# A change to a kernel

A Trainium2 kernel in raw Bass. Each change is traced through the code before it is run; then its result is given, and at the end why.

## The inputs

From the reference program:

~~~python
kernel_name = 'mk_adj_preln_d1_adj_r2_e262c9'
_drawn_inputs = setup_inputs
def setup_inputs(seed: int=0):
    np.random.seed(seed)
    _w = jnp.asarray
    def _rec_inputs():
        import jax
        import jax.numpy as jnp
        _gk = jax.random.key(seed)
        x = -0.0002422 + 1 * jax.random.normal(jax.random.fold_in(_gk, 1), (64, 128, 512), jnp.float32)
        _w = (1.0 + jnp.arange(128, dtype=jnp.float32)) ** (-0.5)
        _w = _w / _w.mean()
        _pij = jnp.clip(0.03125 * _w[:, None] * _w[None, :], 0.0, 1.0)
        _a = jax.random.uniform(jax.random.fold_in(_gk, 2), (64, 128, 128)) < _pij
        adj = _a.astype(jnp.int32)
        return (x, adj)
    x, adj = _rec_inputs()
    def _L0_gnn_setup():
        import jax, jax.numpy as jnp
        import numpy as np
        IN_DIM = 512
        OUT_DIM = 512
        BATCH = 128
        NUM_OBJS = 100
        key = jax.random.key(seed)
        k1, k2, k3, k4, k5 = jax.random.split(key, 5)
        stdv = 1.0 / np.sqrt(OUT_DIM)
        feature = jax.random.normal(k1, (BATCH, NUM_OBJS, IN_DIM), dtype=jnp.float32)
        graph = jax.random.randint(k2, (BATCH, NUM_OBJS, NUM_OBJS), 0, 2, dtype=jnp.int32)
        weight = jax.random.uniform(k3, (IN_DIM, OUT_DIM), dtype=jnp.float32, minval=-stdv, maxval=stdv)
        wq = jax.random.uniform(k4, (IN_DIM, OUT_DIM), dtype=jnp.float32, minval=-stdv, maxval=stdv)
        wk = jax.random.uniform(k5, (IN_DIM, OUT_DIM), dtype=jnp.float32, minval=-stdv, maxval=stdv)
        return {'feature': feature, 'graph': graph, 'weight': weight, 'wq': wq, 'wk': wk}
    _L0_gnn_all = _L0_gnn_setup()
    _L0_gnn_in = {k: v for k, v in _L0_gnn_all.items() if k in ('weight', 'wq', 'wk')}
    del _L0_gnn_all
    return {'x': x, 'adj': adj, 'L0_gnn_weight': _L0_gnn_in['weight'], 'L0_gnn_wq': _L0_gnn_in['wq'], 'L0_gnn_wk': _L0_gnn_in['wk']}
def setup_inputs(seed=0):
    import zlib
    import numpy as np
    out = dict(_drawn_inputs(seed))
    spreads = {}
    factors = {}
    for name, (base, spread) in spreads.items():
        noise = np.random.default_rng([zlib.crc32(name.encode()), seed]).standard_normal(out[name].shape)
        drawn = base * np.exp(spread * noise) if base else spread * noise
        out[name] = jnp.asarray(drawn.astype(out[name].dtype))
    for name, factor in factors.items():
        out[name] = (out[name] * factor).astype(out[name].dtype)
    return out
~~~

## The kernel

This version passes the check below. Parts that the changes do not touch are left out, as marked.

~~~python
import concourse.bass as bass
from concourse import mybir
from contextlib import ExitStack
def graph_attention_kernel(nc, x, adj, weight, wq, wk, out):
    F32, F16, BF16, I32 = mybir.dt.float32, mybir.dt.float16, mybir.dt.bfloat16, mybir.dt.int32
    ALU = mybir.AluOpType
    ACT = mybir.ActivationFunctionType
    AX = mybir.AxisListType
    B, N, D = x.shape
    K = D // N
    GB = 4
    G = B // GB
    HG, HD, HK = GB // 2, D // 2, K // 2
    UNROLL = 4
    LAST = G - 1
    FIRST = 2
# ... lines 17 to 23 stand in the diff
    H_SCALE = 2.0 ** 10
    W_TOP = 2.0 ** 13
    T_SCALE = 2.0 ** 15 / (H_SCALE * D * W_TOP)
    P_SCALE = 2.0 ** 14
    EXP_MASK = 0x7F800000
    INV_BITS = float(0x7F000000)
    assert N == 128 and D == 512 and B % GB == 0 and TURNS > 1 and len(REST) >= 2 and LAST % 2
    def later(g):
        return not (isinstance(g, int) and g == 0)
# ... lines 33 to 53 left out
    with ctx:
        def sb(name, shape, dt):
            return ctx.enter_context(nc.sbuf_tensor(name, shape, dt))
        def pb(name, shape, dt):
            return ctx.enter_context(nc.psum_tensor(name, shape, dt))
        def sem(name):
            return ctx.enter_context(nc.semaphore(name))
# ... lines 61 to 66 left out
        hn_hi = sb("hn_hi", [N, 2, 2 * GB, D], F16)
        hn_lo = sb("hn_lo", [N, 2, 2 * GB, D], F16)
        hT_hi = sb("hT_hi", [N, 2, 2 * GB, K, N], F16)
        hT_lo = sb("hT_lo", [N, 2, 2 * GB, K, N], F16)
        tT_hi = sb("tT_hi", [N, K, GB, N], F16)
        tT_lo = sb("tT_lo", [N, K, GB, N], F16)
        v_hi = sb("v_hi", [N, GB, D], F16)
        v_lo = sb("v_lo", [N, GB, D], F16)
        spare = sb("spare", [N, 4, HG, HD], F32)
        last_out, last_p32 = s32[:, 0].rearrange("p a b -> p (a b)"), s32[:, 1].rearrange("p a (b n) -> p (a b) n", n=N)
        p5_t, p5_v, c22_t, c22_v = (spare[:, k].rearrange("p a b -> p (a b)") for k in range(4))
        w_sb = sb("w_sb", [N, K, D], F32)
        wt32 = sb("wt32", [N, 4, HK, HD], F32)
        w_hi = sb("w_hi", [N, K, D], F16)
        w_lo = sb("w_lo", [N, K, D], F16)
        m_hi = sb("m_hi", [N, K, D], F16)
        m_lo = sb("m_lo", [N, K, D], F16)
        wt_hi = sb("wt_hi", [N, 4, HK, HD], F16)
        wt_lo = sb("wt_lo", [N, 4, HK, HD], F16)
        mt_hi = sb("mt_hi", [N, 4, HK, HD], F16)
        mt_lo = sb("mt_lo", [N, 4, HK, HD], F16)
        wq_sb = hn_hi[:, 1].rearrange("p a d -> p (a d)").bitcast(F32).rearrange("p (k d) -> p k d", k=K)
# ... lines 89 to 106 stand in the diff
        raw_stats = sb("raw_stats", [N, GB, 6], F32)
        mean_var = sb("mean_var", [N, GB, 2], F32)
        eps = sb("eps", [N, GB], F32)
        minus_one = sb("minus_one", [N, GB], F32)
        minus_half = sb("minus_half", [N, GB], F32)
        h_scale = sb("h_scale", [N, GB], F32)
        inv_std = sb("inv_std", [N, GB], F32)
        var_eps = sb("var_eps", [N, GB], F32)
# ... lines 115 to 120 stand in the diff
        exps = sb("exps", [N, GB, N], F32)
        row_sum = sb("row_sum", [N, GB], F32)
        row_sum_s = sb("row_sum_s", [N, GB], F32)
# ... lines 124 to 126 left out
        bank = [pb(f"bank{k}", [N, D], F32) for k in range(7)]
        s_bank = pb("s_bank", [N, GB, N], F32)
        s_flat = s_bank[:].rearrange("p b n -> p (b n)")
        TA, TB, TE, VA, VB, VE, FREE = range(7)
        M_BANK = [bank[k][:] for k in range(K)]
        def t_bank(g):
            return [bank[k][:] for k in (TB, TE, FREE, TA)] if g == 1 else M_BANK
        def v_bank(g):
            return [bank[k][:] for k in ((TB, TE, TA, FREE) if g == 1 else (VB, VE, FREE, TA))]
# ... lines 136 to 142 left out
        wT_bank = [bank[k][:].rearrange("p (k n) -> p k n", k=K) for k in (VB, VE, VA, TE)]
        top_bank = bank[FREE]
# ... lines 145 to 148 left out
        w_loaded = [sem(f"w_loaded{k}") for k in range(2)]
        wq_loaded = [sem(f"wq_loaded{r}") for r in range(K)]
        wk_loaded = [sem(f"wk_loaded{r}") for r in range(K)]
        ident_zeroed = sem("ident_zeroed")
        alpha_zeroed = sem("alpha_zeroed")
        consts_made = sem("consts_made")
        ident_made = sem("ident_made")
        top_step = sem("top_step")
        top_filled = sem("top_filled")
        w_maxed = sem("w_maxed")
        scale_step = sem("scale_step")
        w_hi_made = sem("w_hi_made")
        w_split = sem("w_split")
        wt_summed = sem("wt_summed")
        wt_hi_made = sem("wt_hi_made")
        wt_split = sem("wt_split")
# ... lines 165 to 170 stand in the diff
        m_hi_made = sem("m_hi_made")
        m_split = sem("m_split")
        mt_summed = sem("mt_summed")
        mt_hi_made = sem("mt_hi_made")
        mt_split = sem("mt_split")
        whole_v = sem("whole_v")
# ... lines 177 to 193 left out
        meanvar_made = sem("meanvar_made")
        ln_step = sem("ln_step")
        rstd_made = sem("rstd_made")
        h_made = sem("h_made")
        h_hi_made = sem("h_hi_made")
        h_split = sem("h_split")
# ... lines 200 to 206 stand in the diff
        maskT_landed = [sem(f"maskT_landed{s}") for s in range(2)]
        scores_filled = sem("scores_filled")
        max_found = sem("max_found")
# ... lines 210 to 222 left out
        def _(sp):
# ... lines 224 to 227 left out
            def transpose_mask(g):
                s = g % 2
                sp.wait_ge(mask_made, g + 1)
# ... lines 231 to 243 stand in the diff
            def transpose_h(g):
                if g >= 2:
                    sp.wait_ge(scores_filled, g - 1)
                sp.wait_ge(h_hi_made, GB * (g + 1))
                transpose_part(hT_hi, hn_hi, g % 2, 0, hT_landed)
                sp.wait_ge(h_split, GB * (g + 1))
                transpose_part(hT_lo, hn_lo, g % 2, 0, hT_landed)
            def transpose_sums(g):
                sp.wait_ge(s_hi_made, sums(g, 4))
                transpose_part(hT_hi, hn_hi, g % 2, GB, sT_landed)
                sp.wait_ge(s_split, sums(g, 4))
                transpose_part(hT_lo, hn_lo, g % 2, GB, sT_landed)
# ... lines 256 to 272 left out
            for r in (0, 2):
                sp.dma_start(wk_sb[:, r], wk[r * N:(r + 1) * N, :]).then_inc(wk_loaded[r], 16)
            for r in range(K):
                sp.dma_start(wq_sb[:, r], wq[r * N:(r + 1) * N, :]).then_inc(wq_loaded[r], 16)
            for b in (0, HG):
                sp.dma_start(x_sb[:, 0, b:b + HG], x_dram[:, b:b + HG, :]).then_inc(x0_loaded[b // HG], 16)
            for k in (0, HK):
                sp.dma_start(w_sb[:, k:k + HK], weight.rearrange("(k p) d -> p k d", p=N)[:, k:k + HK]).then_inc(w_loaded[k // HK], 16)
            load_adj(0)
# ... lines 282 to 290 stand in the diff
            transpose_mask(1)
            load_adj(3)
            sp.wait_ge(mt_summed, 4)
# ... lines 294 to 306 left out
        def _(pool):
            nc.gpsimd.memset(ident[:], 0.0).then_inc(ident_zeroed, 1)
            nc.gpsimd.memset(eps[:], EPS).then_inc(consts_made, 1)
            nc.gpsimd.memset(minus_one[:], -1.0).then_inc(consts_made, 1)
            nc.gpsimd.memset(minus_half[:], -0.5).then_inc(consts_made, 1)
            nc.gpsimd.memset(h_scale[:], H_SCALE).then_inc(consts_made, 1)
            nc.gpsimd.memset(ones[:], 1.0).then_inc(consts_made, 1)
# ... lines 314 to 340 stand in the diff
                nc.gpsimd.tensor_tensor(hn_lo[:, s, b], h[:, b], hn_hi[:, s, b], ALU.subtract).then_inc(h_split, 1)
            def quadrant(p, q):
                return h[:, HG * p:HG * (p + 1), HD * q:HD * (q + 1)]
            def sum_s1(g):
                pool.wait_ge(h_made, GB * g + GB)
                nc.gpsimd.tensor_tensor(s32[:, S1], quadrant(1, 0), quadrant(1, 1), ALU.add).then_inc(s_made, 1)
            def sum_s3(g):
                nc.gpsimd.tensor_tensor(s32[:, S3], quadrant(0, 0), quadrant(1, 0), ALU.subtract).then_inc(s_made, 1)
            def sum_s2(g):
                pool.wait_ge(s_made, sums(g, 1))
                nc.gpsimd.tensor_tensor(s32[:, S2], s32[:, S1], quadrant(0, 0), ALU.subtract).then_inc(s_made, 1)
            def sum_s4(g):
                pool.wait_ge(s_made, sums(g, 3))
                nc.gpsimd.tensor_tensor(s32[:, S4], quadrant(0, 1), s32[:, S2], ALU.subtract).then_inc(s_made, 1)
            def lo_of_sum(g, s, n, f):
                pool.wait_ge(s_hi_made, sums(g, n + 1))
                low = hn_lo[:, s, GB + f].rearrange("p (b d) -> p b d", b=HG)
                high = hn_hi[:, s, GB + f].rearrange("p (b d) -> p b d", b=HG)
                nc.gpsimd.tensor_tensor(low, s32[:, f], high, ALU.subtract).then_inc(s_split, 1)
# ... lines 360 to 370 left out
                    lo_of_sum(g, s, n, f)
            def period(g, j):
                layernorm_scales(g + 2)
# ... lines 374 to 391 stand in the diff
            pool.wait_ge(m_copied, K)
            nc.gpsimd.tensor_tensor(mt32[:, T1], m32[:, 0:HK, HD:], m32[:, 0:HK, :HD], ALU.subtract).then_inc(mt_summed, 1)
            nc.gpsimd.tensor_tensor(mt32[:, T3], m32[:, HK:, HD:], m32[:, 0:HK, HD:], ALU.subtract).then_inc(mt_summed, 1)
            pool.wait_ge(mt_summed, 1)
            nc.gpsimd.tensor_tensor(mt32[:, T2], m32[:, HK:, HD:], mt32[:, T1], ALU.subtract).then_inc(mt_summed, 1)
            pool.wait_ge(mt_summed, 3)
            nc.gpsimd.tensor_tensor(mt32[:, T4], m32[:, HK:, :HD], mt32[:, T2], ALU.subtract).then_inc(mt_summed, 1)
# ... lines 399 to 418 left out
            nc.gpsimd.tensor_tensor(last_p32, exps[:], row_inv[:].unsqueeze(2).to_broadcast([N, GB, N]),
                                    ALU.mult).then_inc(last_p, 1)
            pool.wait_ge(out_filled, GB * LAST)
            pool.wait_ge(last_p, 1)
            for c in (slice(0, 2), slice(2, 3), slice(3, 4)):
                pool.wait_ge(p_hi_made, GB * LAST + c.stop)
                nc.gpsimd.tensor_tensor(p_lo[:, c], last_p32[:, c], p_hi[:, c],
                                        ALU.subtract).then_inc(p_split, c.stop - c.start)
            for f in range(2):
                pool.wait_ge(out_scaled, f + 1)
                o = x_sb[:, LAST % UNROLL, 1, HD * f:HD * (f + 1)]
                nc.gpsimd.tensor_tensor(o, o, last_out[:, HD * f:HD * (f + 1)], ALU.add).then_inc(last_added, 1)
        @block.scalar
        def _(act):
# ... lines 433 to 439 stand in the diff
                else:
                    act.wait_ge(s_made, sums(g, 0))
                nc.scalar.activation(h[:, b], x_sb[:, s, b], ACT.Relu, bias=shift[:, b:b + 1],
                                     scale=rstd[:, b:b + 1]).then_inc(h_made, 1)
            def hi_of_h(g, s, b, turns=0, sum_turns=0):
                act.wait_ge(h_made, GB * g + b + 1)
                if b == 0 and not (isinstance(turns, int) and turns == 0):
                    act.wait_ge(hT_landed[s], 2 * 16 * turns)
                if b == 0 and not (isinstance(sum_turns, int) and sum_turns == 0):
                    act.wait_ge(sT_landed[s], 2 * 16 * sum_turns)
                nc.scalar.activation(hn_hi[:, s, b], h[:, b], ACT.Copy).then_inc(h_hi_made, 1)
            def hi_of_sum(g, s, n, f):
                act.wait_ge(s_made, sums(g, n + 1))
                nc.scalar.activation(hn_hi[:, s, GB + f].rearrange("p (b d) -> p b d", b=HG), s32[:, f],
                                     ACT.Copy).then_inc(s_hi_made, 1)
# ... lines 455 to 462 left out
            def copy_p1_t(g):
# ... lines 464 to 467 left out
                nc.scalar.activation(bank[TB][:], bank[TA][:], ACT.Copy).then_inc(t_copied, 1)
            def copy_p5_t(g):
                act.wait_ge(t_filled, made(g, N_P5))
                nc.scalar.activation(p5_t, bank[TE][:], ACT.Copy).then_inc(t_copied, 1)
            def copy_p1_v(g):
                act.wait_ge(v_filled, made_v(g, N_P1))
                act.wait_ge(v_split, 4 * g)
                nc.scalar.activation(bank[VB][:], bank[VA][:], ACT.Copy).then_inc(v_copied, 1)
            def copy_p5_v(g):
                act.wait_ge(v_filled, made_v(g, N_P5))
                nc.scalar.activation(p5_v, bank[VE][:], ACT.Copy).then_inc(v_copied, 1)
            def hi_of_t11(g):
                act.wait_ge(scores_filled, g)
                act.wait_ge(t_filled, made(g, N_P2))
                nc.scalar.activation(t_quadrant(0, 0), t_view(bank[TA][:]), ACT.Copy, scale=T_SCALE).then_inc(t_hi, 1)
# ... lines 483 to 517 left out
            def hi_of_whole_t(g, c):
# ... lines 519 to 521 left out
                nc.scalar.activation(tT_hi[:, c], t_bank(g)[c].rearrange("p (b n) -> p b n", b=GB), ACT.Copy,
                                     scale=T_SCALE).then_inc(t_hi, 1)
            def hi_of_p(g, graphs=range(GB)):
# ... lines 525 to 527 left out
                for b in graphs:
                    nc.scalar.activation(p_hi[:, b], exps[:, b], ACT.Copy, scale=row_inv[:, b:b + 1]).then_inc(p_hi_made, 1)
# ... lines 530 to 569 left out
            for r in range(K):
                act.wait_ge(wkT_filled, r + 1)
                nc.scalar.activation(wkT[:, :, r], wT_bank[r], ACT.Copy).then_inc(wkT_copied, 1)
# ... lines 573 to 596 stand in the diff
                normalise_h(1, 1, b)
                if b > 0:
                    hi_of_h(1, 1, b - 1)
            hi_of_h(1, 1, GB - 1)
            copy_m(K - 1)
            hi_of_whole_t(0, 0)
            hi_of_whole_v(0, 0)
            hi_of_whole_v(0, 1)
            hi_of_whole_t(0, 1)
# ... lines 606 to 626 stand in the diff
            hi_of_p(0)
            hi_of_whole_t(1, 0)
            act.wait_ge(mt_summed, 4)
            for f in range(4):
                nc.scalar.activation(mt_hi[:, f], mt32[:, f], ACT.Copy).then_inc(mt_hi_made, 1)
# ... lines 632 to 639 left out
            normalise_h(3, 3, 0)
            hi_of_h(3, 1, 0, turn(0, 1))
            normalise_h(3, 3, 1)
# ... lines 643 to 673 left out
            hi_of_p(LAST, range(HG + 1, GB))
# ... lines 675 to 677 left out
            for f in range(2):
                cols = slice(HD * f, HD * (f + 1))
                nc.scalar.activation(last_out[:, cols], out_bank(LAST)[1][:, cols], ACT.Copy,
                                     scale=out_unscale[:]).then_inc(out_scaled, 1)
# ... lines 682 to 685 left out
        @block.vector
        def _(vec):
            def stats(g, s, loads, b):
# ... lines 689 to 695 stand in the diff
            def t_quadrant(dst, p, q):
                return dst[:, HK * q:HK * (q + 1), HG * p:HG * (p + 1), :]
            def v_quadrant(dst, p, q):
                return dst[:, HG * p:HG * (p + 1), HD * q:HD * (q + 1)]
            def lo_of_t(g, n, src, p, q):
                vec.wait_ge(t_hi, 4 * g + n + 1)
                nc.vector.scalar_tensor_tensor(t_quadrant(tT_lo, p, q), src.rearrange("p (c b n) -> p c b n", c=HK, b=HG),
                                               T_SCALE, t_quadrant(tT_hi, p, q), ALU.mult, ALU.subtract).then_inc(t_split, 1)
            def lo_of_v(g, n, src, p, q):
                vec.wait_ge(v_hi_made, 4 * g + n + 1)
                nc.vector.scalar_tensor_tensor(v_quadrant(v_lo, p, q), src.rearrange("p (b d) -> p b d", b=HG),
                                               T_SCALE, v_quadrant(v_hi, p, q), ALU.mult, ALU.subtract).then_inc(v_split, 1)
            def sum_x_t(g):
                vec.wait_ge(t_filled, made(g, N_P6))
                vec.wait_ge(t_copied, done(g, 2))
                nc.vector.tensor_tensor(bank[TE][:], bank[TB][:], p5_t, ALU.add).then_inc(t_summed, 1)
            def sum_c22_t(g):
                vec.wait_ge(t_filled, made(g, N_P7))
                nc.vector.tensor_tensor(c22_t, bank[TB][:], p5_t, ALU.add).then_inc(t_summed, 1)
            def sum_x_v(g):
                vec.wait_ge(v_filled, made_v(g, N_P6))
                vec.wait_ge(v_copied, done(g, 2))
                nc.vector.tensor_tensor(bank[VE][:], bank[VB][:], p5_v, ALU.add).then_inc(v_summed, 1)
            def sum_c22_v(g):
                vec.wait_ge(v_filled, made_v(g, N_P7))
                nc.vector.tensor_tensor(c22_v, bank[VB][:], p5_v, ALU.add).then_inc(v_summed, 1)
# ... lines 722 to 726 left out
            def softmax_shift(g, s, loads):
# ... lines 728 to 731 left out
                nc.vector.scalar_tensor_tensor(alpha[:], s_bank[:], 0.0, maskT[:, s], ALU.max,
                                               ALU.mult).then_inc(scores_read, 1)
                vec.wait_ge(scores_read, g + 1)
                nc.vector.tensor_reduce(row_max[:], alpha[:], AX.X, ALU.max).then_inc(max_found, 1)
                vec.wait_ge(max_found, g + 1)
                nc.vector.tensor_scalar(shift_max[:], row_max[:], s_unscale[:], -1.0, ALU.mult,
                                        ALU.mult).then_inc(shift_made, 1)
# ... lines 739 to 794 left out
            def lo_of_whole_v(g, b):
                vec.wait_ge(v_hi_made, GB * g + b + 1)
                nc.vector.scalar_tensor_tensor(v_lo[:, b], v_bank(g)[b], T_SCALE, v_hi[:, b], ALU.mult,
                                               ALU.subtract).then_inc(v_split, 1)
            def lo_of_whole_t(g, c):
                vec.wait_ge(t_hi, K * g + c + 1)
                nc.vector.scalar_tensor_tensor(tT_lo[:, c], t_bank(g)[c].rearrange("p (b n) -> p b n", b=GB), T_SCALE,
                                               tT_hi[:, c], ALU.mult, ALU.subtract).then_inc(t_split, 1)
            def stats_first(b):
                if b % HG == 0:
                    vec.wait_ge(x0_loaded[b // HG], 16)
                nc.vector.bn_stats(raw_stats[:, b], x_sb[:, 0, b]).then_inc(stats_taken, 1)
                vec.wait_ge(stats_taken, b + 1)
                mean_variance(0, b)
            def stats_all(g, s, b):
                stats(g, s, 1, b)
                vec.wait_ge(stats_taken, GB * g + b + 1)
# ... lines 812 to 818 stand in the diff
                nc.vector.tensor_tensor(mt_lo[:, f], mt32[:, f], mt_hi[:, f], ALU.subtract).then_inc(mt_split, 1)
# ... lines 820 to 872 stand in the diff
                stats_all(2, 2, b)
            lo_of_whole_t(0, 0)
            lo_of_whole_v(0, 0)
# ... lines 876 to 883 left out
            vec.wait_ge(scale_step, SCALE_STEPS)
# ... lines 885 to 949 left out
        def _(pe):
            def left(part, s, a):
# ... lines 952 to 954 left out
            def right(part, sums, b):
# ... lines 956 to 1056 left out
            def transpose_wk(r):
                pe.wait_ge(wk_loaded[r], 16)
# ... lines 1059 to 1061 left out
            def transpose_wq(r):
                pe.wait_ge(wq_loaded[r], 16)
                if r < 2:
                    pe.wait_ge(wkT_copied, r + 1)
                else:
                    pe.wait_ge(wqT_copied, r)
                for k in range(K):
                    last = nc.tensor.transpose(wT_bank[r % 2][:, k], wq_sb[:, r, k * N:(k + 1) * N], ident[:])
                last.then_inc(wqT_filled, 1)
            def product_m(c, ks=range(K)):
                pe.wait_ge(wkT_copied, K)
                for k in ks:
                    if c > 0 or k % HK == 0:
                        pe.wait_ge(wqT_copied, c + 2 if c > 0 else k // HK + 1)
                    last = nc.tensor.matmul(M_BANK[c], wqT[:, k, c], wkT[:, k], start=k == 0,
# ... lines 1077 to 1087 stand in the diff
                last.then_inc(whole_v, 1)
            def whole_product_t(g, c):
                s, cols = g % 2, slice(c * N, (c + 1) * N)
                for k in range(K):
                    nc.tensor.matmul(t_bank(g)[c], m_hi[:, k, cols], hT_hi[:, s, 0:GB, k], start=k == 0, stop=False)
                    nc.tensor.matmul(t_bank(g)[c], m_hi[:, k, cols], hT_lo[:, s, 0:GB, k], start=False, stop=False)
                    last = nc.tensor.matmul(t_bank(g)[c], m_lo[:, k, cols], hT_hi[:, s, 0:GB, k], start=False,
# ... lines 1095 to 1097 left out
            zeros = alpha[:, 0:HG].rearrange("p b n -> p (b n)").bitcast(F16)
            for k in range(WARM):
                nc.tensor.matmul(top_bank[:], zeros[:, :N], zeros, start=True, stop=True)
            pe.wait_ge(ident_made, 1)
# ... lines 1102 to 1123 stand in the diff
                whole_product_t(0, c)
            pe.wait_ge(t_split, 1)
            whole_product_v(0, GB - 1)
            scores(0, 0, quadrants=False)
# ... lines 1128 to 1137 left out
            for b in range(GB):
                pe.wait_ge(t_split, K + min(b + 1 + b // HG, GB))
# ... lines 1140 to 1199 left out
~~~

## The check

Each version is built for the chip and then run in the instruction-level simulator with its race detector on. The run must end, and the outputs must be finite and agree with the reference within bounds. A version can fail by a data race, a semaphore race, a deadlock, NaN or inf, wrong values, a read of memory that it has not written, or a refusal by the build. The simulator fills memory that was never written with NaN and refuses most reads of bytes that still belong to an earlier tile.

## Change 1, to the kernel above

~~~diff
--- before.py
+++ after.py
@@ -17,7 +17,8 @@
     LOOPED = FIRST + 1
     TURNS = (LAST - 2 - LOOPED) // UNROLL
     REST = range(LOOPED + TURNS * UNROLL, LAST)
-    SCALE_STEPS = 7
+    SCALE_STEPS = 12
+    KEY_SCALED, QUERY_SCALED, M_SCALED, W_SCALED = 3, 6, 7, 11
     W_SHIFT = 12
     WARM = 6
     EPS = 1e-5
@@ -89,18 +90,20 @@
         wk_sb = hn_lo[:, 1].rearrange("p a d -> p (a d)").bitcast(F32).rearrange("p (k d) -> p k d", k=K)
         wqT = hT_hi[:, 1].rearrange("p a k n -> p (a k n)").bitcast(F32).rearrange("p (k r n) -> p k r n", k=K, r=K)
         wkT = hT_lo[:, 1].rearrange("p a k n -> p (a k n)").bitcast(F32).rearrange("p (k r n) -> p k r n", k=K, r=K)
+        wk_hi, wk_lo = hn_lo[:, 1, 0:K], hn_lo[:, 1, K:2 * K]
+        wk_scaled = spare[:, 0:2].rearrange("p k a d -> p k (a d)")
+        wq_hi, wq_lo = (t[:, 0:2].rearrange("p f a d -> p f (a d)").rearrange("p f (k n) -> p f k n", k=K)
+                        for t in (mt_hi, mt_lo))
         m32 = x_sb[:, 3]
         mt32 = spare
         ident = sb("ident", [N, N], F32)
-        ones = sb("ones", [3, N], F32)
-        top_diag = sb("top_diag", [3, 3], F32)
-        top_col = sb("top_col", [3, 1], F32)
+        ones = sb("ones", [1, N], F32)
+        top_col = sb("top_col", [1, 3], F32)
         w_max = sb("w_max", [N, 3, K], F32)
         w_top = sb("w_top", [N, 3], F32)
         w_top2 = sb("w_top2", [N, 3], F32)
         pow2 = sb("pow2", [N, 3], F32)
-        ipow2 = sb("ipow2", [N, 3], F32)
-        w_scale = sb("w_scale", [N, 1], F32)
+        scale_of = sb("scale_of", [N, 3], F32)
         m_scale = sb("m_scale", [N, 1], F32)
         s_unscale = sb("s_unscale", [N, 1], F32)
         out_unscale = sb("out_unscale", [N, 1], F32)
@@ -115,6 +118,10 @@
         neg_mean = sb("neg_mean", [N, GB], F32)
         rstd = sb("rstd", [N, GB], F32)
         shift = sb("shift", [N, GB], F32)
+        W, QUERY, KEY = range(3)
+        w_scale, key_scale, query_scale = (scale_of[:, i:i + 1] for i in (W, KEY, QUERY))
+        m_factor = W_TOP / (4 * D)
+        M_BACK = m_factor / 2.0 ** (2 * W_SHIFT)
         row_max = sb("row_max", [N, GB], F32)
         shift_max = sb("shift_max", [N, GB], F32)
         alpha = sb("alpha", [N, GB, N], F32)
@@ -165,6 +172,12 @@
         wkT_filled = sem("wkT_filled")
         wqT_filled = sem("wqT_filled")
         wkT_copied = sem("wkT_copied")
+        wk_scaled_made = sem("wk_scaled_made")
+        wk_hi_made = sem("wk_hi_made")
+        wk_lo_pool = sem("wk_lo_pool")
+        wk_lo_vec = sem("wk_lo_vec")
+        wq_hi_made = sem("wq_hi_made")
+        wq_lo_made = sem("wq_lo_made")
         wqT_copied = sem("wqT_copied")
         m_filled = sem("m_filled")
         m_copied = sem("m_copied")
@@ -200,7 +213,8 @@
         s_made = sem("s_made")
         s_hi_made = sem("s_hi_made")
         s_split = sem("s_split")
-        hT0_landed = [sem(f"hT0_landed{b}") for b in range(3)]
+        hT0_hi_landed = [sem(f"hT0_hi_landed{b}") for b in range(3)]
+        hT0_lo_landed = [sem(f"hT0_lo_landed{b}") for b in range(3)]
         hT_landed = [sem(f"hT_landed{s}") for s in range(2)]
         sT_landed = [sem(f"sT_landed{s}") for s in range(2)]
         mask_made = sem("mask_made")
@@ -231,13 +245,13 @@
                 if g >= 2:
                     sp.wait_ge(scores_read, g - 1)
                 sp.dma_start_transpose(maskT[:, s], mask[:, s].rearrange("p b m -> p (b m)")).then_inc(maskT_landed[s], 16)
-            def transpose_first(b, n, landed):
+            def transpose_first(i, b, n):
                 sp.wait_ge(h_hi_made, b + n)
                 sp.dma_start_transpose(hT_hi[:, 0, b:b + n].rearrange("p b k n -> p (b k) n"),
-                                       hn_hi[:, 0, b:b + n].rearrange("p b d -> p (b d)")).then_inc(landed, 16)
+                                       hn_hi[:, 0, b:b + n].rearrange("p b d -> p (b d)")).then_inc(hT0_hi_landed[i], 16)
                 sp.wait_ge(h_split, b + n)
                 sp.dma_start_transpose(hT_lo[:, 0, b:b + n].rearrange("p b k n -> p (b k) n"),
-                                       hn_lo[:, 0, b:b + n].rearrange("p b d -> p (b d)")).then_inc(landed, 16)
+                                       hn_lo[:, 0, b:b + n].rearrange("p b d -> p (b d)")).then_inc(hT0_lo_landed[i], 16)
             def transpose_part(dst, src, s, f, landed):
                 sp.dma_start_transpose(dst[:, s, f:f + GB].rearrange("p b k n -> p (b k) n"),
                                        src[:, s, f:f + GB].rearrange("p b d -> p (b d)")).then_inc(landed[s], 16)
@@ -282,9 +296,9 @@
             load_x(1)
             load_adj(1)
             load_x(2)
-            transpose_first(0, 1, hT0_landed[0])
-            transpose_first(1, 1, hT0_landed[1])
-            transpose_first(2, 2, hT0_landed[2])
+            transpose_first(0, 0, 1)
+            transpose_first(1, 1, 1)
+            transpose_first(2, 2, 2)
             transpose_h(1)
             transpose_mask(0)
             load_adj(2)
@@ -314,27 +328,29 @@
             pool.wait_ge(ident_zeroed, 1)
             nc.gpsimd.affine_select(out=ident[:], in_=ident[:], compare_op=ALU.not_equal, fill=1.0, base=0,
                                     pattern=[[-1, N]], channel_multiplier=1).then_inc(ident_made, 1)
-            def first_scales(f):
-                c = slice(HG * f, HG * (f + 1))
-                pool.wait_ge(meanvar_made, HG * (f + 1))
+            def first_scales(g, f):
+                c, n = slice(HG * f, HG * (f + 1)), 8 * g + 4 * f
+                pool.wait_ge(meanvar_made, GB * g + HG * (f + 1))
+                if g > 0:
+                    pool.wait_ge(h_made, GB * g)
                 nc.gpsimd.tensor_tensor(var_eps[:, c], mean_var[:, c, 1], eps[:, c], ALU.add).then_inc(ln_step, 1)
                 nc.gpsimd.tensor_tensor(neg_mean[:, c], mean_var[:, c, 0], minus_one[:, c], ALU.mult).then_inc(ln_step, 1)
-                pool.wait_ge(ln_step, 4 * f + 2)
+                pool.wait_ge(ln_step, n + 2)
                 nc.gpsimd.tensor_tensor(inv_std[:, c], var_eps[:, c], minus_half[:, c], ALU.pow).then_inc(ln_step, 1)
-                pool.wait_ge(ln_step, 4 * f + 3)
+                pool.wait_ge(ln_step, n + 3)
                 nc.gpsimd.tensor_tensor(rstd[:, c], inv_std[:, c], h_scale[:, c], ALU.mult).then_inc(ln_step, 1)
-                pool.wait_ge(ln_step, 4 * f + 4)
+                pool.wait_ge(ln_step, n + 4)
                 nc.gpsimd.tensor_tensor(shift[:, c], neg_mean[:, c], rstd[:, c], ALU.mult).then_inc(rstd_made, 1)
             def layernorm_scales(g):
                 pool.wait_ge(meanvar_made, GB * g + GB)
                 pool.wait_ge(h_made, GB * g)
                 nc.gpsimd.tensor_tensor(var_eps[:], mean_var[:, :, 1], eps[:], ALU.add).then_inc(ln_step, 1)
                 nc.gpsimd.tensor_tensor(neg_mean[:], mean_var[:, :, 0], minus_one[:], ALU.mult).then_inc(ln_step, 1)
-                pool.wait_ge(ln_step, 4 * g + 6)
+                pool.wait_ge(ln_step, 4 * g + 10)
                 nc.gpsimd.tensor_tensor(inv_std[:], var_eps[:], minus_half[:], ALU.pow).then_inc(ln_step, 1)
-                pool.wait_ge(ln_step, 4 * g + 7)
+                pool.wait_ge(ln_step, 4 * g + 11)
                 nc.gpsimd.tensor_tensor(rstd[:], inv_std[:], h_scale[:], ALU.mult).then_inc(ln_step, 1)
-                pool.wait_ge(ln_step, 4 * g + 8)
+                pool.wait_ge(ln_step, 4 * g + 12)
                 nc.gpsimd.tensor_tensor(shift[:], neg_mean[:], rstd[:], ALU.mult).then_inc(rstd_made, 1)
             def lo_of_h(g, s, b):
                 pool.wait_ge(h_hi_made, GB * g + b + 1)
@@ -374,18 +390,24 @@
                 sums_of_h(g + 2, j % 2)
                 lows_of_sums(g + 2, j % 2)
             pool.wait_ge(consts_made, 5)
-            first_scales(0)
-            first_scales(1)
+            for k in range(2):
+                pool.wait_ge(wk_scaled_made, k + 1)
+                pool.wait_ge(wk_hi_made, k + 1)
+                nc.gpsimd.tensor_tensor(wk_lo[:, k], wk_scaled[:, k], wk_hi[:, k], ALU.subtract).then_inc(wk_lo_pool, 1)
+            first_scales(0, 0)
+            first_scales(0, 1)
             for b in range(GB):
                 lo_of_h(0, 0, b)
-            pool.wait_ge(w_split, K)
+            for k in range(2):
+                pool.wait_ge(w_loaded[k], 16)
             nc.gpsimd.tensor_tensor(wt32[:, T1], w_sb[:, 0:HK, HD:], w_sb[:, 0:HK, :HD], ALU.subtract).then_inc(wt_summed, 1)
             nc.gpsimd.tensor_tensor(wt32[:, T3], w_sb[:, HK:, HD:], w_sb[:, 0:HK, HD:], ALU.subtract).then_inc(wt_summed, 1)
             pool.wait_ge(wt_summed, 1)
             nc.gpsimd.tensor_tensor(wt32[:, T2], w_sb[:, HK:, HD:], wt32[:, T1], ALU.subtract).then_inc(wt_summed, 1)
             pool.wait_ge(wt_summed, 3)
             nc.gpsimd.tensor_tensor(wt32[:, T4], w_sb[:, HK:, :HD], wt32[:, T2], ALU.subtract).then_inc(wt_summed, 1)
-            layernorm_scales(1)
+            first_scales(1, 0)
+            first_scales(1, 1)
             for b in range(GB):
                 lo_of_h(1, 1, b)
             layernorm_scales(2)
@@ -433,7 +455,7 @@
             for r in (1, 3):
                 act.dma_start(wk_sb[:, r], wk[r * N:(r + 1) * N, :]).then_inc(wk_loaded[r], 16)
             def normalise_h(g, s, b):
-                act.wait_ge(rstd_made, 1 if isinstance(g, int) and g == 0 and b < HG else g + 2)
+                act.wait_ge(rstd_made, 2 * g + 1 + b // HG if isinstance(g, int) and g < 2 else g + 3)
                 if isinstance(g, int) and g <= FIRST:
                     if g > 0:
                         act.wait_ge(h_split, GB * (g - 1) + b + 1)
@@ -573,24 +595,40 @@
             act.wait_ge(wqT_filled, 1)
             for k in (0, HK):
                 nc.scalar.activation(wqT[:, k:k + HK, 0], wT_bank[0][:, k:k + HK], ACT.Copy).then_inc(wqT_copied, 1)
-            for r in range(1, K):
+            act.wait_ge(wqT_filled, 2)
+            nc.scalar.activation(wqT[:, :, 1], wT_bank[1], ACT.Copy).then_inc(wqT_copied, 1)
+            act.wait_ge(scale_step, KEY_SCALED)
+            for k in range(K):
+                if k < 2:
+                    nc.scalar.activation(wk_scaled[:, k], wkT[:, k].rearrange("p r n -> p (r n)"), ACT.Copy,
+                                         scale=key_scale).then_inc(wk_scaled_made, 1)
+                nc.scalar.activation(wk_hi[:, k], wkT[:, k].rearrange("p r n -> p (r n)"), ACT.Copy,
+                                     scale=key_scale).then_inc(wk_hi_made, 1)
+            def hi_of_wq(r):
                 act.wait_ge(wqT_filled, r + 1)
-                nc.scalar.activation(wqT[:, :, r], wT_bank[r % 2], ACT.Copy).then_inc(wqT_copied, 1)
-            for b in range(GB):
-                normalise_h(0, 0, b)
-                if b > 0:
-                    hi_of_h(0, 0, b - 1)
-            hi_of_h(0, 0, GB - 1)
+                act.wait_ge(scale_step, QUERY_SCALED)
+                nc.scalar.activation(wq_hi[:, r - 2], wT_bank[r % 2], ACT.Copy, scale=query_scale).then_inc(wq_hi_made, 1)
+            normalise_h(0, 0, 0)
+            normalise_h(0, 0, 1)
+            hi_of_h(0, 0, 0)
+            hi_of_wq(2)
+            normalise_h(0, 0, 2)
+            hi_of_h(0, 0, 1)
+            hi_of_wq(3)
+            normalise_h(0, 0, 3)
+            hi_of_h(0, 0, 2)
+            hi_of_h(0, 0, 3)
             def copy_m(k):
                 act.wait_ge(m_split, k + 1)
-                nc.scalar.activation(m32[:, k], M_BANK[k], ACT.Copy, scale=m_scale[:]).then_inc(m_copied, 1)
-            act.wait_ge(scale_step, 3)
+                nc.scalar.activation(m32[:, k], M_BANK[k], ACT.Copy,
+                                     scale=m_scale[:] if k < 2 else M_BACK).then_inc(m_copied, 1)
+            act.wait_ge(scale_step, W_SCALED)
             for k in range(K):
-                nc.scalar.activation(w_hi[:, k], w_sb[:, k], ACT.Copy, scale=w_scale[:]).then_inc(w_hi_made, 1)
-            act.wait_ge(scale_step, 5)
+                nc.scalar.activation(w_hi[:, k], w_sb[:, k], ACT.Copy, scale=w_scale).then_inc(w_hi_made, 1)
             for k in range(K):
                 act.wait_ge(m_filled, k + 1)
-                nc.scalar.activation(m_hi[:, k], M_BANK[k], ACT.Copy, scale=m_scale[:]).then_inc(m_hi_made, 1)
+                nc.scalar.activation(m_hi[:, k], M_BANK[k], ACT.Copy,
+                                     scale=m_scale[:] if k < 2 else M_BACK).then_inc(m_hi_made, 1)
             for k in range(K - 1):
                 copy_m(k)
             for b in range(GB):
@@ -606,21 +644,24 @@
             hi_of_whole_v(0, 2)
             act.wait_ge(wt_summed, 4)
             for f in range(2):
-                nc.scalar.activation(wt_hi[:, f], wt32[:, f], ACT.Copy, scale=w_scale[:]).then_inc(wt_hi_made, 1)
+                nc.scalar.activation(wt_hi[:, f], wt32[:, f], ACT.Copy, scale=w_scale).then_inc(wt_hi_made, 1)
             hi_of_whole_t(0, 2)
             for f in range(2, 4):
-                nc.scalar.activation(wt_hi[:, f], wt32[:, f], ACT.Copy, scale=w_scale[:]).then_inc(wt_hi_made, 1)
+                nc.scalar.activation(wt_hi[:, f], wt32[:, f], ACT.Copy, scale=w_scale).then_inc(wt_hi_made, 1)
             hi_of_whole_t(0, 3)
             normalise_h(2, 2, 0)
             normalise_h(2, 2, 1)
             hi_of_whole_v(0, 3)
-            act.wait_ge(hT0_landed[0], 2 * 16)
+            act.wait_ge(hT0_hi_landed[0], 16)
+            act.wait_ge(hT0_lo_landed[0], 16)
             hi_of_h(2, 0, 0)
-            act.wait_ge(hT0_landed[1], 2 * 16)
+            act.wait_ge(hT0_hi_landed[1], 16)
+            act.wait_ge(hT0_lo_landed[1], 16)
             hi_of_h(2, 0, 1)
             normalise_h(2, 2, 2)
             normalise_h(2, 2, 3)
-            act.wait_ge(hT0_landed[2], 2 * 16)
+            act.wait_ge(hT0_hi_landed[2], 16)
+            act.wait_ge(hT0_lo_landed[2], 16)
             hi_of_h(2, 0, 2)
             hi_of_h(2, 0, 3)
             exponentials(0)
@@ -689,7 +730,7 @@
                 if b == 0:
                     vec.wait_ge(x_loaded[s], 16 * (loads - (s == 0)))
                     if later(g):
-                        vec.wait_ge(rstd_made, g + 1)
+                        vec.wait_ge(rstd_made, 2 if isinstance(g, int) and g == 1 else g + 2)
                 nc.vector.bn_stats(raw_stats[:, b], x_sb[:, s, b]).then_inc(stats_taken, 1)
             def mean_variance(g, b):
                 nc.vector.bn_aggr(mean_var[:, b], raw_stats[:, b]).then_inc(meanvar_made, 1)
@@ -812,7 +853,7 @@
                 mean_variance(g, b)
             def lo_of_wt(f):
                 vec.wait_ge(wt_hi_made, f + 1)
-                nc.vector.scalar_tensor_tensor(wt_lo[:, f], wt32[:, f], w_scale[:], wt_hi[:, f], ALU.mult,
+                nc.vector.scalar_tensor_tensor(wt_lo[:, f], wt32[:, f], w_scale, wt_hi[:, f], ALU.mult,
                                                ALU.subtract).then_inc(wt_split, 1)
             def lo_of_mt(f):
                 vec.wait_ge(mt_hi_made, f + 1)
@@ -820,53 +861,82 @@
             def weight_max(w, dst):
                 nc.vector.tensor_reduce(dst, w, AX.X, ALU.max, apply_absolute_value=True).then_inc(w_maxed, 1)
             nc.vector.memset(alpha[:, 0:2], 0.0).then_inc(alpha_zeroed, 1)
+            def top(i):
+                nc.vector.tensor_reduce(w_top[:, i:i + 1], w_max[:, i], AX.X, ALU.max).then_inc(top_step, 1)
+            def top_row(i, n):
+                vec.wait_ge(top_filled, 2 * n + 1)
+                nc.vector.tensor_reduce(top_col[:, i:i + 1], top_bank[0:1, 0:N], AX.X, ALU.max).then_inc(top_step, 1)
+            def power(i, n, steps):
+                vec.wait_ge(top_filled, 2 * n + 2)
+                nc.vector.tensor_scalar(w_top2[:, i:i + 1], top_bank[:, N:N + 1], 2.0 ** -60, 2.0 ** 60, ALU.max,
+                                        ALU.min).then_inc(scale_step, 1)
+                vec.wait_ge(scale_step, steps + 1)
+                nc.vector.tensor_scalar(pow2[:, i:i + 1].bitcast(I32), w_top2[:, i:i + 1].bitcast(I32), EXP_MASK, None,
+                                        ALU.bitwise_and).then_inc(scale_step, 1)
+                vec.wait_ge(scale_step, steps + 2)
+                nc.vector.tensor_scalar(scale_of[:, i:i + 1].bitcast(I32), pow2[:, i:i + 1].bitcast(I32), -1.0,
+                                        INV_BITS + W_SHIFT * 2.0 ** 23, ALU.mult, ALU.add).then_inc(scale_step, 1)
+            def key_max(r):
+                vec.wait_ge(wk_loaded[r], 16)
+                weight_max(wk_sb[:, r], w_max[:, KEY, r:r + 1])
+            def query_max(r):
+                vec.wait_ge(wq_loaded[r], 16)
+                weight_max(wq_sb[:, r], w_max[:, QUERY, r:r + 1])
+            def lo_of_wq(r):
+                vec.wait_ge(wq_hi_made, r - 1)
+                nc.vector.scalar_tensor_tensor(wq_lo[:, r - 2], wT_bank[r % 2], query_scale, wq_hi[:, r - 2], ALU.mult,
+                                               ALU.subtract).then_inc(wq_lo_made, 1)
+            def lo_of_wk(k):
+                vec.wait_ge(wk_hi_made, k + 1)
+                nc.vector.scalar_tensor_tensor(wk_lo[:, k], wkT[:, k].rearrange("p r n -> p (r n)"), key_scale, wk_hi[:, k],
+                                               ALU.mult, ALU.subtract).then_inc(wk_lo_vec, 1)
             for r in range(K):
-                vec.wait_ge(wk_loaded[r], 16)
-                weight_max(wk_sb[:, r], w_max[:, 2, r:r + 1])
-            for r in range(K):
-                vec.wait_ge(wq_loaded[r], 16)
-                weight_max(wq_sb[:, r], w_max[:, 1, r:r + 1])
-            for b in range(GB):
-                stats_first(b)
+                key_max(r)
+            vec.wait_ge(w_maxed, K)
+            top(KEY)
+            query_max(0)
+            top_row(KEY, 0)
+            query_max(1)
+            power(KEY, 0, 0)
+            query_max(2)
+            stats_first(0)
+            stats_first(1)
+            query_max(3)
+            vec.wait_ge(w_maxed, 2 * K)
+            top(QUERY)
+            stats_first(2)
+            top_row(QUERY, 1)
+            stats_first(3)
+            power(QUERY, 1, KEY_SCALED)
+            vec.wait_ge(scale_step, QUERY_SCALED)
+            nc.vector.scalar_tensor_tensor(m_scale[:], key_scale, M_BACK, query_scale, ALU.mult, ALU.mult).then_inc(scale_step, 1)
+            nc.vector.scalar_tensor_tensor(s_unscale[:], pow2[:, QUERY:QUERY + 1], 1.0 / (H_SCALE ** 2 * T_SCALE * m_factor),
+                                           pow2[:, KEY:KEY + 1], ALU.mult, ALU.mult).then_inc(scale_step, 1)
             for k in range(2):
                 vec.wait_ge(w_loaded[k], 16)
-                weight_max(w_sb[:, HK * k:HK * (k + 1)], w_max[:, 0, HK * k:HK * (k + 1)])
+                weight_max(w_sb[:, HK * k:HK * (k + 1)], w_max[:, W, HK * k:HK * (k + 1)])
             vec.wait_ge(w_maxed, 2 * K + 2)
-            nc.vector.tensor_reduce(w_top[:], w_max[:], AX.X, ALU.max).then_inc(top_step, 1)
-            vec.wait_ge(top_filled, 1)
-            nc.vector.tensor_reduce(top_col[:], top_bank[0:3, 0:N], AX.X, ALU.max).then_inc(top_step, 1)
-            vec.wait_ge(top_step, 2)
-            nc.vector.tensor_scalar(top_diag[:], ident[0:3, 0:3], top_col[:], None, ALU.mult).then_inc(top_step, 1)
-            vec.wait_ge(top_filled, 2)
-            nc.vector.tensor_scalar(w_top2[:], top_bank[:, N:N + 3], 2.0 ** -60, 2.0 ** 60, ALU.max,
-                                    ALU.min).then_inc(scale_step, 1)
-            vec.wait_ge(scale_step, 1)
-            nc.vector.tensor_scalar(pow2[:].bitcast(I32), w_top2[:].bitcast(I32), EXP_MASK, None,
-                                    ALU.bitwise_and).then_inc(scale_step, 1)
-            vec.wait_ge(scale_step, 2)
-            nc.vector.tensor_scalar(w_scale[:].bitcast(I32), pow2[:, 0:1].bitcast(I32), -1.0, INV_BITS + W_SHIFT * 2.0 ** 23,
-                                    ALU.mult, ALU.add).then_inc(scale_step, 1)
+            top(W)
+            lo_of_wq(2)
+            top_row(W, 2)
+            lo_of_wq(3)
+            power(W, 2, M_SCALED + 1)
+            lo_of_wk(2)
+            lo_of_wk(3)
             for k in range(K):
                 vec.wait_ge(w_hi_made, k + 1)
-                nc.vector.scalar_tensor_tensor(w_lo[:, k], w_sb[:, k], w_scale[:], w_hi[:, k], ALU.mult,
+                nc.vector.scalar_tensor_tensor(w_lo[:, k], w_sb[:, k], w_scale, w_hi[:, k], ALU.mult,
                                                ALU.subtract).then_inc(w_split, 1)
-            nc.vector.tensor_scalar(ipow2[:].bitcast(I32), pow2[:].bitcast(I32), -1.0, INV_BITS, ALU.mult,
-                                    ALU.add).then_inc(scale_step, 1)
-            vec.wait_ge(scale_step, 4)
-            w_factor, m_factor = 2.0 ** W_SHIFT, W_TOP / (4 * D)
-            nc.vector.scalar_tensor_tensor(m_scale[:], ipow2[:, 1:2], m_factor, ipow2[:, 2:3], ALU.mult,
-                                           ALU.mult).then_inc(scale_step, 1)
-            nc.vector.tensor_scalar(out_unscale[:], pow2[:, 0:1], 1.0 / (P_SCALE * H_SCALE * T_SCALE * w_factor), None,
+            nc.vector.tensor_scalar(out_unscale[:], pow2[:, W:W + 1], 1.0 / (P_SCALE * H_SCALE * T_SCALE * 2.0 ** W_SHIFT), None,
                                     ALU.mult).then_inc(scale_step, 1)
-            nc.vector.scalar_tensor_tensor(s_unscale[:], pow2[:, 1:2], 1.0 / (H_SCALE ** 2 * T_SCALE * m_factor),
-                                           pow2[:, 2:3], ALU.mult, ALU.mult).then_inc(scale_step, 1)
-            for b in range(GB):
-                stats_all(1, 1, b)
-            vec.wait_ge(scale_step, 5)
+            stats_all(1, 1, 0)
+            stats_all(1, 1, 1)
             for k in range(K):
                 vec.wait_ge(m_hi_made, k + 1)
-                nc.vector.scalar_tensor_tensor(m_lo[:, k], M_BANK[k], m_scale[:], m_hi[:, k], ALU.mult,
+                nc.vector.scalar_tensor_tensor(m_lo[:, k], M_BANK[k], m_scale[:] if k < 2 else M_BACK, m_hi[:, k], ALU.mult,
                                                ALU.subtract).then_inc(m_split, 1)
+            stats_all(1, 1, 2)
+            stats_all(1, 1, 3)
             make_mask(0, 0, 1)
             make_mask(1, 1, 1)
             for b in range(GB):
@@ -1077,11 +1147,24 @@
                                             stop=k == K - 1)
                 if k == K - 1:
                     last.then_inc(m_filled, 1)
+            def spread_top(i, n):
+                pe.wait_ge(top_step, 2 * n + 1)
+                nc.tensor.transpose(top_bank[0:1, 0:N], w_top[:, i:i + 1], ident[:]).then_inc(top_filled, 1)
+            def spread_row(i, n):
+                pe.wait_ge(top_step, 2 * n + 2)
+                pe.wait_ge(consts_made, 5)
+                nc.tensor.matmul(top_bank[:, N:N + 1], ones[:], top_col[:, i:i + 1], start=True, stop=True).then_inc(top_filled, 1)
+            def scaled_m(c, left, right, k, start=False, stop=False):
+                mm = nc.tensor.matmul(M_BANK[c], left[:, c - 2, k], right[:, k], start=start, stop=stop)
+                if stop:
+                    mm.then_inc(m_filled, 1)
+            def first_v(b, left, right, k, start=False, stop=False):
+                mm = nc.tensor.matmul(v_bank(0)[b], left[:, 0, b, k], right[:, k], start=start, stop=stop)
+                if stop:
+                    mm.then_inc(whole_v, 1)
             def whole_product_v(g, b):
                 s, dst = g % 2, v_bank(g)[b]
                 for k in range(K):
-                    if g == 0 and b == 0:
-                        pe.wait_ge(w_split, k + 1)
                     nc.tensor.matmul(dst, hT_hi[:, s, b, k], w_hi[:, k], start=k == 0, stop=False)
                     nc.tensor.matmul(dst, hT_hi[:, s, b, k], w_lo[:, k], start=False, stop=False)
                     last = nc.tensor.matmul(dst, hT_lo[:, s, b, k], w_hi[:, k], start=False, stop=k == K - 1)
@@ -1102,22 +1185,61 @@
             for r in range(K):
                 transpose_wk(r)
             transpose_wq(0)
+            spread_top(KEY, 0)
             transpose_wq(1)
+            spread_row(KEY, 0)
             product_m(0)
             transpose_wq(2)
             transpose_wq(3)
-            product_m(1)
-            pe.wait_ge(top_step, 1)
-            nc.tensor.transpose(top_bank[0:3, 0:N], w_top[:], ident[:]).then_inc(top_filled, 1)
-            product_m(2, range(1))
-            pe.wait_ge(top_step, 3)
-            pe.wait_ge(consts_made, 5)
-            nc.tensor.matmul(top_bank[:, N:N + 3], ones[:], top_diag[:], start=True, stop=True).then_inc(top_filled, 1)
-            product_m(2, range(1, K))
-            product_m(3)
-            for b in range(GB - 1):
-                pe.wait_ge(hT0_landed[b], 2 * 16)
-                whole_product_v(0, b)
+            spread_top(QUERY, 1)
+            product_m(1, range(1))
+            spread_row(QUERY, 1)
+            product_m(1, range(1, K))
+            pe.wait_ge(wk_hi_made, K)
+            for c in (2, 3):
+                pe.wait_ge(wq_hi_made, c - 1)
+                for k in range(K):
+                    scaled_m(c, wq_hi, wk_hi, k, start=k == 0)
+            spread_top(W, 2)
+            pe.wait_ge(wk_lo_pool, 2)
+            for c in (2, 3):
+                for k in range(2):
+                    scaled_m(c, wq_hi, wk_lo, k)
+            spread_row(W, 2)
+            for c in (2, 3):
+                pe.wait_ge(wq_lo_made, c - 1)
+                for k in range(K):
+                    scaled_m(c, wq_lo, wk_hi, k)
+            for k in (2, 3):
+                pe.wait_ge(wk_lo_vec, k - 1)
+                for c in (2, 3):
+                    scaled_m(c, wq_hi, wk_lo, k, stop=k == K - 1)
+            pe.wait_ge(hT0_hi_landed[0], 16)
+            for k in range(K):
+                pe.wait_ge(w_hi_made, k + 1)
+                first_v(0, hT_hi, w_hi, k, start=k == 0)
+            pe.wait_ge(hT0_lo_landed[0], 16)
+            for k in range(K):
+                first_v(0, hT_lo, w_hi, k)
+            pe.wait_ge(hT0_hi_landed[1], 16)
+            for k in range(K):
+                first_v(1, hT_hi, w_hi, k, start=k == 0)
+            for k in range(K):
+                pe.wait_ge(w_split, k + 1)
+                first_v(0, hT_hi, w_lo, k, stop=k == K - 1)
+            for k in range(K):
+                first_v(1, hT_hi, w_lo, k)
+            pe.wait_ge(hT0_lo_landed[1], 16)
+            for k in range(K):
+                first_v(1, hT_lo, w_hi, k, stop=k == K - 1)
+            pe.wait_ge(hT0_hi_landed[2], 16)
+            for k in range(K):
+                first_v(2, hT_hi, w_hi, k, start=k == 0)
+            for k in range(K):
+                first_v(2, hT_hi, w_lo, k)
+            pe.wait_ge(hT0_lo_landed[2], 16)
+            for k in range(K):
+                first_v(2, hT_lo, w_hi, k, stop=k == K - 1)
             pe.wait_ge(m_split, K)
             for c in range(K):
                 pe.wait_ge(m_copied, c + 1)
~~~

### Trace

**Step 1. The diff, in order.**
- Constants: SCALE_STEPS becomes 12, with marks 3, 6, 7, 11.
- Views: wk_hi/wk_lo over hn_lo[:,1], wk_scaled over spare[:,0:2], wq_hi/wq_lo over mt_hi/mt_lo[:,0:2]. ones is [1,N], top_col [1,3]; scale_of replaces w_scale and ipow2; top_diag goes.
- W, QUERY, KEY = 0, 1, 2; M_BACK.
- Six new semaphores; hT0_landed splits into hi and lo.
- SP: transpose_first takes an index.
- Pool: first_scales(g, f), new ln_step values, two wk_lo rows, wt32 waits on w_loaded.
- ACT: new rstd_made counts, wk_scaled, wk_hi, wq_hi, M_BACK for banks 2 and 3.
- Vector: three separate maximum chains, lo_of_wq, lo_of_wk, stats(1) divided.
- PE: spread_top/spread_row, scaled_m, first_v.

**Step 2. Are the aliased bytes free when written?** wk_sb holds 4*512 fp32 = 8192 bytes; wk_hi is its first 4096 (rows 0, 1) and wk_lo its last (rows 2, 3). wk_hi is written by ACT after `act.wait_ge(scale_step, KEY_SCALED)`, which follows `vec.wait_ge(w_maxed, K)`, so the maxima have read all rows. ACT also waited `wkT_filled, r + 1` up to 4, so PE's transposes are done. Pool writes wk_lo only after wk_hi_made. Both sets of readers precede the writes.

**Step 3. When are those views overwritten?** lo_of_h(1,1,b) writes hn_lo[:,1,0:4] after h_hi_made 5..8. ACT issues those hi_of_h after `act.wait_ge(m_filled, 4)`, and the fourth m_filled is the last scaled_m, itself behind wk_lo_vec 2 and wk_lo_pool 2. So all reads of wk_hi, by PE, Pool and Vector, are finished. wkT (hT_lo[:,1]) falls first to transpose_h(1), later still. wq_hi and wq_lo fall to mt_hi and mt_lo, behind mt_summed and so m_copied 4. wk_scaled falls to mt32 behind m_copied 4, after Pool's own reads reached PE through wk_lo_pool.

**Step 4. Layouts.** wq_hi[:, r-2] is [128,4,128], the shape of wT_bank[r % 2]; scaled_m takes [:, c-2, k], the block wqT[:, k, c] would be. wk_hi[:, k] is [128,512], the flattened wkT[:, k]. Pool subtracts SBUF operands only, so the Trainium skill's rule that GpSimd cannot touch PSUM is kept; Vector's lo_of_wq has one PSUM tensor input.

**Step 5. Maximum chains and counts.** top_step runs KEY 1, 2; QUERY 3, 4; W 5, 6. PE waits 2n+1 and 2n+2: 1, 2, 3, 4, 5, 6. top_filled is matched by Vector at 2n+1 and 2n+2. w_maxed: 4, 8, 10 against K, 2K, 2K+2. scale_step: KEY 1..3, QUERY 4..6 with waits 4 and 5, m_scale 7, s_unscale 8, W 9..11 with waits 9 and 10, out_unscale 12. Marks 3, 6, 7, 11 and 12 agree.

Could PE overwrite bank 6 while power still reads it? spread_top(QUERY) needs top_step 3, and top(QUERY) stands behind `vec.wait_ge(scale_step, steps + 1)` of KEY, which proves that read complete. W behaves alike. The spread matmul is [1,128] by [1,1] into [128,1], ones being covered by consts_made 5.

**Step 6. Values.** scale_of bits are 266*2^23 minus the exponent bits, which is 2^12/pow2, exact in fp32 as a multiple of 2^23. Scaled weights stay under 2^13, inside fp16. m_scale = key_scale*query_scale*m_factor/2^24 = m_factor/(pk*pq). Banks 2 and 3 already hold M*2^24/(pk*pq), so M_BACK gives the same scale. `if k < 2` picks the matching banks everywhere: m_hi, m_lo and copy_m. s_unscale and out_unscale keep their formulas.

**Step 7. PSUM banks.** wT_bank[0], [1] are banks 4, 5; M_BANK 0..3; top 6; v_bank(0) is 4, 5, 6, 0. transpose_wq(2) waits wqT_copied 2, both half copies of r = 0; transpose_wq(3) waits 3. scaled_m into banks 2 and 3, which held wT_bank[3] and [2], follows wkT_copied 4. first_v(0) into bank 4 comes after `pe.wait_ge(wq_lo_made, c - 1)` reached 2, so ACT and Vector have left banks 4 and 5. first_v(2) into bank 6 follows w_hi_made, which follows W_SCALED and the last power read. ACT's hi_of_wq and Vector's lo_of_wq of one bank are ordered by wq_hi_made.

**Step 8. Accumulation.** For c = 2, 3: hi*hi with start at k = 0, hi*lo for k = 0, 1, lo*hi for all k, hi*lo for k = 2, 3 with stop at 3. Twelve products each, none repeated. The two groups lie in different banks, so the Trainium skill's warning on PSUM zero regions (one start clears another group's bits in the same bank) does not bite. product_m(1) split at k = 1 has spread_row between, in bank 6. first_v likewise makes twelve per b, in banks 4, 5, 6; whole_v rises in order 0, 1, 2.

**Step 9. Layernorm counts.** ln_step gains 4 per half: n = 0, 4, 8, 12, then 16; layernorm_scales(2) waits 18, 19, 20, which is 4g+10..12. rstd_made: 1, 2, 3, 4, then 5 = g+3 at g = 2, 6 at g = 3. normalise_h(1) waits 3 for b < 2, then 4. stats(1) waits 2, stats(2) waits 4, stats(3) waits 5: each means the former mean_var is consumed. first_scales(1, f) waits h_made 4 before replacing rstd and shift.

**Step 10. Deadlock?** Vector's lo_of_wq(2) needs ACT's hi_of_wq(2), behind rstd_made 1, behind Pool's wk_lo rows and meanvar 2, from stats_first(0), (1), already issued. hi_of_wq(3) needs rstd_made 2, from stats_first(3), behind top_row(QUERY), answered by PE after transpose_wq(3), which needs only early copies. spread_row(W) needs top_row(W), behind lo_of_wq(2), which waits on nothing PE has ahead. power(W) follows, releasing w_hi. m_filled 4 needs wk_lo_vec 2, issued before Vector waits on w_hi. Vector's m_lo needs m_hi_made 4, and ACT's m_hi does not need stats(1). stats_all(1,1,2) then releases rstd_made 4. No cycle appears.

**Step 11. Removed waits.** Pool's wt32 dropped w_split, but its reads of w_sb are covered by w_loaded 0 and 1. whole_product_v(0, 3) dropped its w_split wait, but first_v already waited w_split 4 and both halves of hT0 index 2, which spans graphs 2 and 3. m_lo dropped scale_step 5; power(W) waits 9 and 10, beyond 7. hi_of_h(2) waits hi and lo landings per index.

**Step 12. Forecast.** No fault was found on any printed path. The riskiest new access is wk_hi/wk_lo over wk_sb and then under hn_lo[:,1]; it is closed by `act.wait_ge(scale_step, KEY_SCALED)` before and `act.wait_ge(m_filled, k + 1)` after. Waits in the left-out lines are not seen and remain the main doubt. A pass is expected.

Verdict before the run: it passes the check (chance of passing: 86 in 100).

### Result

The version failed with a data race.

~~~text
RaceCondition: Single-core race (core 0)
READ(hT_lo) without proper synchronization with prior op WRITE(hT_lo) which is Activation instruction #5, but this READ is only synchronized with Activation instructions through #4.
Prior Instruction I-978 : ACT Activation wait:S[wkT_filled]>=3 out=[dt.float32@hT_lo_set+2304:[[4096, 128], [512, 4], [1, 128]]] in=[dt.float32@bank3_set:[[512, 128], [1, 512]], 0, 1, 0] func=ActivationFunctionType.Copy  update:S[wkT_copied]++1
Current Instruction I-987 : ACT Activation wait:S[scale_step]>=3 out=[dt.float32@spare_set:[[2048, 128], [1, 512]]] in=[dt.float32@hT_lo_set+2048:[[4096, 128], [1, 512]], 0, dt.float32@scale_of_set+2:[[3, 128], [1, 1]], 0] func=ActivationFunctionType.Copy  update:S[wk_scaled_made]++1
~~~

## Trying a fix

The current instruction I-987 is the first wk_scaled activation, gated by scale_step >= 3. It reads 512 fp32 elements of hT_lo from offset 2048, which is wkT[:, 0]. The prior I-978, Activation instruction #5, is the r = 2 copy into wkT[:, :, 2]: offset 2304 is 2048 + 2 * 128, so both touch the same columns. Queue order on ACT does not show that its own write has finished. scale_step 3 reaches ACT from Vector, behind top_filled 2 from PE; before spread_row(KEY, 0) PE last waited wkT_copied 2 in transpose_wq(1), so the copies r = 2 and r = 3 stay uncovered. The change set this off by adding ACT reads of wkT. A repair can supply wkT_copied K to ACT before that loop; one wait there covers all wk_scaled and wk_hi reads. Vector's lo_of_wk follows wk_hi_made and inherits it.

~~~diff
--- before.py
+++ after.py
@@ -598,4 +598,5 @@
             act.wait_ge(wqT_filled, 2)
             nc.scalar.activation(wqT[:, :, 1], wT_bank[1], ACT.Copy).then_inc(wqT_copied, 1)
+            act.wait_ge(wkT_copied, K)
             act.wait_ge(scale_step, KEY_SCALED)
             for k in range(K):
~~~

All four wkT_copied increments come from earlier ACT copies, which need only PE's transposes, so the wait is satisfiable and covers every column that the new loop reads. No count changes and no increment of wkT_copied lies beyond K. The other printed reads of data made on the same engine, such as h, scale_of and w_max, already have waits. The remaining risk is a second fault hidden by this one, in the reordered layernorm or among left-out lines. Chance of passing: 85 in 100.

The patched version passed the check.

The run confirms that the missing `wkT_copied` wait was the fault and that the hidden second fault feared in the forecast did not appear; the patched version was not run on a chip. The patch cures the fault. ACT reads columns of all four copies, so a count of `K` is no more order than the reads need. Nothing of the change is given up, and no other printed place needs mending.

## Why change 1 failed

The deciding rule is that, off TensorE, queue order on an engine does not show that its own write has finished: a read of what its own engine wrote must be ordered after that write's completion, by a wait that proves it, direct or by a chain of waits through other engines, or by an explicit drain. Before the change PE was the printed reader of wkT, and `pe.wait_ge(wkT_copied, K)` in `product_m` protected it.

For the chip it is unclear. The Trainium skill's Vector page measured stale same-engine reads, one through a ScalarE accumulator output, but here other ACT copies and waits lie between.

The trace in hindsight. What Step 2 states holds, but it stopped short. It cited "ACT also waited `wkT_filled, r + 1` up to 4, so PE's transposes are done" and asked only whether old readers of the wk_sb bytes had finished. That wait orders PE before ACT; it says nothing of ACT's own writes to wkT. Step 4 then checked the shape of the flattened `wkT[:, k]` without asking which semaphore proves its producer complete. ACT program order was silently taken as completion.

The printed code showed the pattern: `hi_of_h` has ACT wait on `h_made`, which ACT itself increments.

Step 12 ranked the overlay as the riskiest access, found no fault on any printed path and expected a pass; the fault lay on a printed path, and the forecast was false. Two smaller statements were also wrong, without effect on the result. Step 10 lets `stats_all(1, 1, 2)` release rstd_made 4, but `first_scales(1, 1)` waits for `meanvar_made` 8, which `stats_all(1, 1, 3)` brings. Step 11 says that `whole_product_v(0, 3)` dropped a w_split wait, but the removed wait stood under `if g == 0 and b == 0`, so that call never had it.

To carry over. When a change makes an engine read a buffer that the same engine wrote, find what proves that write complete, such as a wait on its own completion semaphore, a chain through other engines or an explicit drain, and count how many of the writes it covers; here the chain through PE and Vector proved 2 of 4.
